# A change to a kernel

A Trainium2 kernel in Tile for eight cores. Each change is traced through the code before it is run; then its result is given, and at the end why.

## The inputs

From the reference program:

~~~python
kernel_name = 'mk_decoder_postln_d1_seqx_r8_ae8476'
~~~

The reference program's inputs, by name, type and shape, before any split over the cores:

~~~text
x: bfloat16 [16, 56, 128]
ctx_1024: bfloat16 [16, 1500, 128]
mask_1x1xSxS2_ff0: bfloat16 [1, 1, 56, 1500]
L0_attn_Wq: bfloat16 [128, 128]
L0_attn_bq: bfloat16 [128]
L0_attn_Wk: bfloat16 [128, 128]
L0_attn_bk: bfloat16 [128]
L0_attn_Wv: bfloat16 [128, 128]
L0_attn_bv: bfloat16 [128]
L0_attn_Wo: bfloat16 [128, 128]
L0_attn_bo: bfloat16 [128]
L0_attn_slopes: bfloat16 [16]
L0_xattn_Wq: bfloat16 [128, 128]
L0_xattn_bq: bfloat16 [128]
L0_xattn_Wk: bfloat16 [128, 128]
L0_xattn_bk: bfloat16 [128]
L0_xattn_Wv: bfloat16 [128, 128]
L0_xattn_bv: bfloat16 [128]
L0_xattn_Wo: bfloat16 [128, 128]
L0_xattn_bo: bfloat16 [128]
L0_ffn_shared_w1: bfloat16 [512, 128]
L0_ffn_shared_b1: bfloat16 [512]
L0_ffn_shared_w2: bfloat16 [128, 512]
L0_ffn_shared_b2: bfloat16 [128]
L0_ffn_router_w: bfloat16 [8, 128]
L0_ffn_router_b: bfloat16 [8]
L0_ffn_spec_w1: bfloat16 [8, 512, 128]
L0_ffn_spec_b1: bfloat16 [8, 512]
L0_ffn_spec_w2: bfloat16 [8, 128, 512]
L0_ffn_spec_b2: bfloat16 [8, 128]
~~~

## The kernel

This version passes the check below.

~~~python
import math
import ml_dtypes
import numpy as np
import concourse.bass as bass
import concourse.tile as tile
from concourse import mybir
BF = mybir.dt.bfloat16
F32 = mybir.dt.float32
AF = mybir.ActivationFunctionType
ALU = mybir.AluOpType
AX = mybir.AxisListType
NB = 2
Q = 56
TOK = NB * Q
D = 128
KT = 12
KP = 125
SK = 1500
NE = 8
FF = 512
REM = 12
EPS = 1e-5
GROUPS = [list(range(8))]
CORES = ("core_a", "core_b", "hbm")
def input_shard_spec():
    return {
        "x": (CORES, None, None),
        "ctx_1024": (CORES, None, None),
        "L0_ffn_spec_w1": (CORES, None, None),
        "L0_ffn_spec_w2": (CORES, None, None),
    }
def _tables():
    p = np.arange(128)
    own = ((p[:, None] % 64) // 8 == np.arange(8)[None, :]).astype(np.float32)
    kpos = np.zeros((128, 64), np.float32)
    lim = np.zeros((128, 2), np.float32)
    for base in (0, 64):
        kpos[base, :Q] = np.arange(Q) - (Q - 1)
        kpos[base + 1, :Q] = np.arange(Q)
        lim[base, 1] = 3e38
        lim[base + 1, 0] = -3e38
    m4 = ((p[:, None] % 32) // 8 == np.arange(4)[None, :]).astype(np.float32)
    eq = (p[:, None] % 64 == np.arange(Q)[None, :]).astype(np.float32)
    bt = np.concatenate([np.eye(128, dtype=np.float32), own, kpos, lim, m4, eq], axis=1)
    return bt.astype(ml_dtypes.bfloat16)
LO, HI = 1e-25, 1e20
SLOW = (3, 6, 9, 13, 16, 18)
FOLD = (2, 5, 8, 11)
BURSTS = (3, 7, 11, 15, 19, 21, 23)
ORDER = (tuple(range(KT)), (0, 1, 2, 3, 4, 5, 6, 7, 9, 10, 8, 11))
PARTS = (slice(0, 72), slice(72, TOK))
COUNTS = ((2 * Q, 0, 2, SK // 2), (Q, 2, 2, 32), (128, 4, 4, 224))
def kernel(tc, ins, outs):
    nc = tc.nc
    PE, DVE, ACT, POOL, SP = nc.tensor, nc.vector, nc.scalar, nc.gpsimd, nc.sync
    ins = {k: v[tuple(slice(None) for _ in v.shape)] for k, v in ins.items()}
    out = outs[0][:, :, :]
    bt_np = _tables()
    bt_d = nc.inline_tensor(bt_np, name="bt_tab")
    NBT = bt_np.shape[1]
    with (
        tc.sbuf_pool(name="cst", bufs=1) as cst,
        tc.sbuf_pool(name="wrk", bufs=1) as wrk,
        tc.sbuf_pool(name="prob", bufs=3) as prob,
        tc.manual_schedule(),
    ):
        psA_cm = tc.psum_pool(name="psA", bufs=1)
        psA = psA_cm.__enter__()
        def bank(slot, name, dtype=F32):
            return psA.tile([128, 512] if dtype == F32 else [128, 1024], dtype, name=name, tag=f"a{slot}", bufs=1)
        bt = cst.tile([128, NBT], BF, name="bt")
        x_sb = cst.tile([TOK, D], BF, name="x_sb")
        w1 = [cst.tile([128, D], BF, name=f"w1_{i}") for i in range(4)]
        w2 = [cst.tile([128, D], BF, name=f"w2_{i}") for i in range(4)]
        ctxT = [cst.tile([128, SK], BF, name=f"ctxT{b}") for b in range(NB)]
        ctxr = cst.tile([NB * REM, D], BF, name="ctxr")
        bcol = [cst.tile([128, 1], BF, name=f"bcol{i}") for i in range(6)]
        sl = cst.tile([128, 8], BF, name="sl")
        msk = cst.tile([2 * Q, SK // 2], BF, name="msk")
        mskt = cst.tile([128, len(FOLD) * KP], BF, name="mskt")
        rtw = cst.tile([NE, D], BF, name="rtw")
        shw1 = cst.tile([128, 4, D], BF, name="shw1")
        shw2 = cst.tile([128, FF], BF, name="shw2")
        spw1 = cst.tile([128, 4, D], BF, name="spw1")
        spw2 = cst.tile([128, FF], BF, name="spw2")
        zrow = cst.tile([128, 3, D], BF, name="zrow")
        b2m = cst.tile([128, D], BF, name="b2m")
        b1r = cst.tile([128, D], BF, name="b1r")
        ones = cst.tile([128, 32], BF, name="ones")
        one0 = cst.tile([128, TOK], BF, name="one0")
        epsc = cst.tile([128, 1], F32, name="epsc")
        mhalf = cst.tile([128, 1], F32, name="mhalf")
        xT = wrk.tile([128, NB, 64], BF, name="xT")
        v1 = wrk.tile([128, 16, NB, 9], BF, name="v1")
        combp = wrk.tile([128, 128], BF, name="combp")
        warmer = cst.tile([128, 512], BF, name="warmer")
        SP.dma_start(out=x_sb[:], in_=ins["x"].rearrange("b q d -> (b q) d"))
        ACT.dma_start(out=bt[:], in_=bt_d[:, :])
        SP.dma_start(out=w1[0][:], in_=ins["L0_attn_Wq"])
        ACT.dma_start(out=w1[1][:], in_=ins["L0_attn_Wk"])
        ACT.preload_act_table_set("natural_log_exp_and_others")
        SP.dma_start(out=w1[2][:], in_=ins["L0_attn_Wv"])
        SP.dma_start(out=w2[1][:], in_=ins["L0_xattn_Wk"])
        SP.dma_start_transpose(out=ctxT[0][:, :SK - REM], in_=ins["ctx_1024"][0, :SK - REM])
        ACT.dma_start(out=w1[3][:], in_=ins["L0_attn_Wo"])
        ACT.dma_start(out=w2[2][:], in_=ins["L0_xattn_Wv"])
        SP.dma_start(out=ctxr[:], in_=ins["ctx_1024"][:, SK - REM:])
        SP.dma_start(out=w2[0][:], in_=ins["L0_xattn_Wq"])
        for h in range(2):
            SP.dma_start(out=msk[Q * h:Q * h + Q], in_=ins["mask_1x1xSxS2_ff0"][0, 0, :, SK // 2 * h:SK // 2 * (h + 1)])
        SP.dma_start(out=spw1[:], in_=ins["L0_ffn_spec_w1"][0].rearrange("(c p) d -> p c d", c=4))
        SP.dma_start(out=spw2[:], in_=ins["L0_ffn_spec_w2"][0])
        SP.dma_start_transpose(out=ctxT[1][:, :SK - REM], in_=ins["ctx_1024"][1, :SK - REM])
        SP.dma_start(out=shw1[:], in_=ins["L0_ffn_shared_w1"].rearrange("(c p) d -> p c d", c=4))
        SP.dma_start(out=shw2[:], in_=ins["L0_ffn_shared_w2"])
        SP.dma_start(out=w2[3][:], in_=ins["L0_xattn_Wo"])
        for r in range(2):
            SP.dma_start(out=mskt[64 * r:64 * r + Q].rearrange("q (t k) -> q t k", k=KP),
                         in_=ins["mask_1x1xSxS2_ff0"][0, 0].rearrange("q (t s k) -> q t s k", s=3, k=KP)[:, :, 2])
        def bias_col(i, n):
            POOL.dma_start(out=bcol[i][:], in_=ins[n].unsqueeze(1))
        for r in range(2):
            POOL.dma_start(out=sl[64 * r:64 * r + 64, :],
                           in_=ins["L0_attn_slopes"][8 * r:8 * r + 8].unsqueeze(0).to_broadcast([64, 8]))
        bias_col(0, "L0_attn_bq")
        bias_col(1, "L0_attn_bk")
        bias_col(2, "L0_attn_bv")
        bias_col(3, "L0_xattn_bk")
        DVE.memset(warmer[:], 0.0)
        DVE.memset(zrow[:], 0.0)
        POOL.dma_start(out=zrow[0:1, 0], in_=ins["L0_attn_bo"].unsqueeze(0))
        slr = cst.tile([128, 8, Q], BF, name="slr")
        lim = bt[:, 200:202]
        bias_col(4, "L0_xattn_bq")
        bias_col(5, "L0_xattn_bv")
        DVE.memset(xT[:], 0.0)
        DVE.memset(v1[:], 0.0)
        for b in range(NB):
            DVE.memset(v1[64 * b:64 * b + Q, :, b, 8:9], 1.0)
        DVE.memset(epsc[:], EPS)
        DVE.memset(one0[:], 0.0)
        DVE.memset(one0[0:1, :], 1.0)
        DVE.memset(b1r[:], 0.0)
        DVE.memset(b2m[:], 0.0)
        DVE.memset(combp[:], 0.0)
        DVE.memset(combp[:, 8:9], 1.0)
        DVE.memset(ones[:], 1.0)
        DVE.memset(mhalf[:], -0.5)
        POOL.dma_start(out=zrow[0:1, 1], in_=ins["L0_xattn_bo"].unsqueeze(0))
        POOL.dma_start(out=b2m[0:8], in_=ins["L0_ffn_spec_b2"])
        POOL.dma_start(out=b2m[8:9], in_=ins["L0_ffn_shared_b2"].unsqueeze(0))
        POOL.dma_start(out=zrow[0:1, 2, :NE], in_=ins["L0_ffn_router_b"].unsqueeze(0))
        POOL.dma_start(out=rtw[:], in_=ins["L0_ffn_router_w"])
        POOL.dma_start(out=b1r[0:4], in_=ins["L0_ffn_shared_b1"].rearrange("(c p) -> c p", c=4))
        POOL.dma_start(out=b1r[4:36], in_=ins["L0_ffn_spec_b1"].rearrange("e (c p) -> (e c) p", c=4))
        o = 0
        ident = bt[:, o:o + 128]; o += 128
        own8 = bt[:, o:o + 8]; o += 8
        kpos = bt[:, o:o + 64]; o += 64
        lim = bt[:, o:o + 2]; o += 2
        m4 = bt[:, o:o + 4]; o += 4
        eq = bt[:, o:o + Q]; o += Q
        bv2 = cst.tile([128, TOK], BF, name="bv2")
        POOL.tensor_copy(out=bv2[:], in_=bcol[5][:].to_broadcast([128, TOK]))
        eqr = cst.tile([128, 8, Q], BF, name="eqr")
        POOL.tensor_copy(out=eqr[:], in_=eq.unsqueeze(1).to_broadcast([128, 8, Q]))
        cnt = wrk.tile([128, 8], F32, name="cnt")
        want = wrk.tile([128, 8], F32, name="want")
        raw = wrk.tile([2 * Q, 2], F32, name="raw")
        junk = wrk.tile([128, SK // 2], BF, name="junk")
        POOL.memset(cnt[:], 0.0)
        POOL.memset(want[:], 0.0)
        for p, c, n, v in COUNTS:
            POOL.memset(want[:p, c:c + n], float(v))
        band = cst.tile([128, 36, TOK], BF, name="band")
        for e in range(9):
            POOL.tensor_copy(out=band[:, 4 * e:4 * e + 4],
                             in_=ident[:, 4 * e:4 * e + 4].unsqueeze(2).to_broadcast([128, 4, TOK]))
        def ln_stats(r, name):
            st = wrk.tile([TOK, 6], F32, name=name + "_st")
            mv = wrk.tile([TOK, 2], F32, name=name + "_mv")
            DVE.bn_stats(out=st[:], in_=r)
            DVE.bn_aggr(out=mv[:], in_=st[:])
            return mv
        def rstd_act(mv, name):
            rs = wrk.tile([TOK, 1], F32, name=name + "_rs")
            lv = wrk.tile([TOK, 1], F32, name=name + "_lv")
            ACT.activation(out=lv[:], in_=mv[:, 1:2], func=AF.Ln, bias=epsc[:TOK, 0:1])
            ACT.activation(out=rs[:], in_=lv[:], func=AF.Exp, scale=-0.5)
            return rs
        def normalise(mv, rs, r, o):
            DVE.tensor_scalar(out=o, in0=r, scalar1=mv[:, 0:1], scalar2=rs[:, 0:1], op0=ALU.subtract, op1=ALU.mult)
        def w_T(slot, w, name, evict):
            pt = bank(slot, name + "_p", BF)
            PE.transpose(pt[:, :D], w[:], ident)
            t = cst.tile([128, D], BF, name=name)
            evict(t[:], pt[:, :D])
            return t[:]
        def by_dve(o, i):
            DVE.tensor_copy(out=o, in_=i)
        def by_act(o, i):
            ACT.activation(out=o, in_=i, func=AF.Copy)
        def q_scale(qps, bias, name):
            qs = wrk.tile([128, TOK], BF, name=name + "_s")
            DVE.tensor_scalar(out=qs[:], in0=qps, scalar1=bias, scalar2=1.0 / math.sqrt(8.0), op0=ALU.add, op1=ALU.mult)
            return qs
        def q_block(qs, b, name):
            t = wrk.tile([128, 8, Q], BF, name=f"{name}_{b}")
            DVE.tensor_tensor(out=t[:], in0=qs[:, Q * b:Q * b + Q].unsqueeze(1).to_broadcast([128, 8, Q]),
                              in1=own[:], op=ALU.mult)
            return t
        def warm(slot, n, w=128):
            scratch = bank(slot, "scratch")
            for _ in range(n):
                PE.matmul(scratch[:, :w], warmer[:, :128], warmer[:, :w], start=True, stop=True)
        own = cst.tile([128, 8, Q], BF, name="own")
        k2 = [cst.tile([128, SK], BF, name=f"k2_{b}") for b in range(NB)]
        v2 = [cst.tile([KP, KT, D], BF, name=f"v2_{b}") for b in range(NB)]
        def keys_mm(slot, b, h):
            t = bank(slot, f"pk2_{b}{h}")
            PE.matmul(t[:, :500], wk2T, ctxT[b][:, 500 * h:500 * h + 500], start=True, stop=True)
            return t
        def keys_out(b, h, t):
            ACT.activation(out=k2[b][:, 500 * h:500 * h + 500], in_=t[:, :500], func=AF.Identity, bias=bcol[3][:, 0:1])
        def keys(slot, b, h):
            keys_out(b, h, keys_mm(slot, b, h))
        def values_mm(b, h, t):
            for i in range(4):
                k = 4 * h + i
                PE.matmul(t[:KP, 128 * i:128 * i + 128], ctxT[b][:, KP * k:KP * k + KP], wv2T, start=True, stop=True)
        def values_out(b, h, t):
            DVE.tensor_copy(out=v2[b][:, 4 * h:4 * h + 4].rearrange("p t d -> p (t d)"), in_=t[:KP, :])
        for slot in (0, 1, 2, 4, 5, 3):
            warm(slot, 1, 448)
        px = bank(0, "px", BF)
        PE.transpose(px[:, :TOK], x_sb[:], ident[:TOK, :TOK])
        DVE.tensor_copy(out=xT[:, :, :Q], in_=px[:, :TOK].rearrange("p (b q) -> p b q", b=NB))
        wqT = w_T(1, w1[0], "wqT", by_dve)
        DVE.tensor_copy(out=own[:], in_=own8.unsqueeze(2).to_broadcast([128, 8, Q]))
        warm(7, 3)
        wkT = w_T(2, w1[1], "wkT", by_act)
        xTf = xT[:].rearrange("p b q -> p (b q)")
        pq = bank(4, "pq")
        PE.matmul(pq[:, :128], wqT, xTf, start=True, stop=True)
        warm(7, 3)
        pk = bank(5, "pk")
        PE.matmul(pk[:, :128], wkT, xTf, start=True, stop=True)
        kT = wrk.tile([128, NB, 64], BF, name="kT")
        qs1 = wrk.tile([128, NB, Q], BF, name="qs1")
        DVE.tensor_scalar(out=qs1[:], in0=pq[:, :128].rearrange("p (b q) -> p b q", b=NB)[:, :, :Q], scalar1=bcol[0][:, 0:1],
                          scalar2=1.0 / math.sqrt(8.0), op0=ALU.add, op1=ALU.mult)
        ACT.activation(out=kT[:].rearrange("p b q -> p (b q)"), in_=pk[:, :128], func=AF.Identity, bias=bcol[1][:, 0:1])
        qs1f = qs1[:].rearrange("p b q -> p (b q)")
        qb1 = [q_block(qs1f, b, "qb1") for b in range(NB)]
        DVE.tensor_scalar(out=slr[:], in0=sl[:].unsqueeze(2).to_broadcast([128, 8, Q]), scalar1=lim[:, 0:1],
                          scalar2=lim[:, 1:2], op0=ALU.max, op1=ALU.min)
        wvT = w_T(3, w1[2], "wvT", by_act)
        warm(7, 4)
        s1 = [bank(6 + r, f"s1_{r}") for r in range(2)]
        def self_scores(b):
            for r in range(2):
                PE.matmul(s1[r][64 * b:64 * b + 64, :448], kT[64 * r:64 * r + 64, b],
                          qb1[b][64 * r:64 * r + 64].rearrange("p h q -> p (h q)"), start=True, stop=False)
        self_scores(0)
        self_scores(1)
        for r in range(2):
            for b in range(NB):
                PE.matmul(s1[r][64 * b:64 * b + 64, :448], kpos[64 * r:64 * r + 64, :],
                          slr[64 * r:64 * r + 64].rearrange("p h q -> p (h q)"), start=False, stop=True)
        pv = bank(0, "pv")
        PE.matmul(pv[:, :D], xTf, wvT, start=True, stop=True)
        for b in range(NB):
            DVE.tensor_copy(out=v1[64 * b:64 * b + Q, :, b, 0:8], in_=pv[64 * b:64 * b + Q, :D].rearrange("p (h d) -> p h d", d=8))
        p1 = wrk.tile([128, 2, 8, Q], BF, name="p1")
        for r in range(2):
            ACT.activation(out=p1[:, r].rearrange("p h q -> p (h q)"), in_=s1[r][:, :448], func=AF.Exp)
        wk2T = w_T(1, w2[1], "wk2T", by_dve)
        woT = w_T(2, w1[3], "woT", by_dve)
        warm(5, 2, 448)
        prx = bank(3, "prx", BF)
        PE.transpose(prx[:, :NB * REM], ctxr[:], ident[:NB * REM, :NB * REM])
        for b in range(NB):
            DVE.tensor_copy(out=ctxT[b][:, SK - REM:], in_=prx[:, REM * b:REM * b + REM])
        wv2T = w_T(4, w2[2], "wv2T", by_dve)
        pn = bank(5, "pn")
        for r in range(2):
            for h in range(8):
                e = 8 * r + h
                PE.matmul(pn[:Q, 18 * e:18 * e + 18], p1[:, r, h], v1[:, e].rearrange("p b n -> p (b n)"), start=True, stop=True)
        pn4 = pn[:Q, :288].rearrange("p (h b n) -> p h b n", h=16, b=NB)
        rd1 = wrk.tile([Q, 16, NB], F32, name="rd1")
        DVE.reciprocal(out=rd1[:], in_=pn4[:, :, :, 8])
        on1 = wrk.tile([Q, NB, 16, 8], BF, name="on1")
        DVE.tensor_tensor(out=on1[:].rearrange("p b h d -> p h b d"), in0=pn4[:, :, :, 0:8],
                          in1=rd1[:].unsqueeze(3).to_broadcast([Q, 16, NB, 8]), op=ALU.mult)
        wq2T = w_T(0, w2[0], "wq2T", by_dve)
        keys(6, 0, 0)
        keys(7, 0, 1)
        pot = bank(2, "pot", BF)
        for b in range(NB):
            PE.transpose(pot[:, Q * b:Q * b + Q], on1[:, b].rearrange("p h d -> p (h d)"), ident[:Q, :Q])
        oT = wrk.tile([128, TOK], BF, name="oT")
        DVE.tensor_scalar(out=oT[:], in0=pot[:, :TOK], scalar1=bcol[2][:, 0:1], scalar2=None, op0=ALU.add)
        po1 = bank(3, "po1")
        PE.matmul(po1[:TOK, :D], ident[:TOK, :TOK], x_sb[:], start=True, stop=False)
        PE.matmul(po1[:TOK, :D], one0[:], zrow[:, 0], start=False, stop=False)
        PE.matmul(po1[:TOK, :D], oT[:], woT, start=False, stop=True)
        tk = keys_mm(7, 0, 2)
        tv = [bank(0, "pv2_0")]
        values_mm(0, 0, tv[0])
        mv1 = ln_stats(po1[:TOK, :D], "ln1")
        rs1 = rstd_act(mv1, "ln1")
        r1 = wrk.tile([TOK, D], F32, name="r1")
        DVE.tensor_copy(out=r1[:], in_=po1[:TOK, :D])
        values_out(0, 0, tv[0])
        pm = bank(4, "pm", BF)
        for t in range(KT // 2):
            PE.transpose(pm[:KP, 128 * t:128 * t + 2 * Q], msk[:, KP * t:KP * t + KP], ident[:2 * Q, :2 * Q])
        em = cst.tile([KP, 2, KT // 2, Q], BF, name="em")
        ACT.activation(out=em[:].rearrange("p a t q -> p t a q"),
                       in_=pm[:KP, :768].rearrange("p (t c) -> p t c", t=KT // 2)[:, :, :2 * Q].rearrange("p t (a q) -> p t a q", a=2),
                       func=AF.Exp)
        em = em[:].rearrange("p a t q -> p (a t) q")
        keys_out(0, 2, tk)
        x1b = wrk.tile([TOK, D], BF, name="x1b")
        normalise(mv1, rs1, r1[:], x1b[:])
        tv.append(bank(1, "pv2_1"))
        values_mm(0, 1, tv[1])
        px1 = bank(3, "px1", BF)
        PE.transpose(px1[:, :TOK], x1b[:], ident[:TOK, :TOK])
        x1T = wrk.tile([128, TOK], BF, name="x1T")
        DVE.tensor_copy(out=x1T[:], in_=px1[:, :TOK])
        keys(5, 1, 0)
        pq2 = bank(2, "pq2")
        PE.matmul(pq2[:, :TOK], wq2T, x1T[:], start=True, stop=True)
        qs2 = q_scale(pq2[:, :TOK], bcol[4][:, 0:1], "qb2")
        qb2 = [q_block(qs2, 0, "qb2")]
        mskc = cst.tile([128, len(FOLD) * KP], BF, name="mskc")
        keys(0, 1, 1)
        warm(6, 2, 448)
        values_out(0, 1, tv[1])
        psA_cm.__exit__(None, None, None)
        class Hidden:
            def __init__(self, sfx, reuse):
                self.sfx, self.tiles = sfx, {}
                self.cm = tc.psum_pool(name="psH" + sfx, bufs=1, reuse_waits=reuse)
                self.pool = self.cm.__enter__()
            def bias(self, e, pool=None):
                self.tiles[e] = self.bank(f"ph{e}", pool)
                PE.matmul(self.tiles[e][:, :448], b1r[:], band[:, 4 * e:4 * e + 4].rearrange("p c t -> p (c t)"),
                          start=True, stop=False, skip_group_check=True)
            def bias_by_act(self, e):
                self.tiles[e] = self.bank(f"ph{e}")
                ACT.activation(out=self.tiles[e][:, :448].rearrange("p (c t) -> p c t", t=TOK),
                               in_=late["b1c"][:, 4 * e:4 * e + 4].unsqueeze(2).to_broadcast([128, 4, TOK]), func=AF.Copy)
            def bank(self, name, pool=None, dtype=F32):
                if pool:
                    return pool.tile([128, 512], F32, name=name + self.sfx, tag="sm", bufs=2)
                return self.pool.tile([128, 512] if dtype == F32 else [128, 1024], dtype, name=name + self.sfx, tag="h", bufs=6)
            def close(self):
                self.cm.__exit__(None, None, None)
        def finish(r2, mv2, sfx, fast, hid, smalls):
            rs2 = rstd_act(mv2, "ln2" + sfx)
            ACT.preload_act_table(AF.Gelu_apprx_tanh)
            hp = hid.tiles
            def small(name, dtype=F32):
                return smalls.tile([128, 512] if dtype == F32 else [128, 1024], dtype, name=name, tag="sm", bufs=2)
            def weights(e):
                return sh_w[:] if e == 0 else all_w[:, e - 1]
            hg = {}
            accs2 = [wrk.tile([TOK, D], F32, name=f"acc{i}" + sfx) for i in range(2)]
            def hidden_mm(e):
                for c in range(4):
                    PE.matmul(hp[e][:, TOK * c:TOK * c + TOK], weights(e)[:, 128 * c:128 * c + 128], x2T[:, 0],
                              start=False, stop=(c == 3), skip_group_check=True)
            def hidden_act(e):
                hg[e] = wrk.tile([128, 4, TOK], BF, name=f"hg{e}" + sfx)
                ACT.activation(out=hg[e][:].rearrange("p c t -> p (c t)"), in_=hp[e][:, :448], func=AF.Gelu_apprx_tanh)
            def expert_h(e):
                hidden_mm(e)
                hidden_act(e)
            pys = {}
            def expert_mm(e):
                pys[e] = small("py0" + sfx) if e == 0 else hid.bank(f"py{e}")
                for c in range(4):
                    PE.matmul(pys[e][:TOK, :D], hg[e][:, c], weights(e)[:, FF + 128 * c:FF + 128 * c + 128],
                              start=(c == 0), stop=(c == 3 and e > 0))
            def expert_add(e):
                ys = pys[e][:TOK, :D]
                if e == 0:
                    DVE.tensor_tensor(out=accs2[1][:], in0=ys, in1=accs2[1][:], op=ALU.add)
                elif e == 2:
                    DVE.tensor_scalar(out=accs2[1][:], in0=ys, scalar1=comb[:, 1:2], scalar2=None, op0=ALU.mult)
                else:
                    a = accs2[0 if e in (1, 3, 5, 6, 8) else 1]
                    DVE.scalar_tensor_tensor(out=a[:], in0=ys, scalar=comb[:, e - 1:e], in1=x2[:] if e == 1 else a[:],
                                             op0=ALU.mult, op1=ALU.add)
            def expert_y(e):
                expert_mm(e)
                expert_add(e)
            x2b = wrk.tile([TOK, D], BF, name="x2b" + sfx)
            normalise(mv2, rs2, r2, x2b[:])
            x2 = wrk.tile([TOK, D], F32, name="x2" + sfx)
            POOL.tensor_scalar(out=x2[:], in0=r2, scalar1=mv2[:, 0:1], scalar2=rs2[:, 0:1], op0=ALU.subtract, op1=ALU.mult)
            x2l = wrk.tile([TOK, D], BF, name="x2l" + sfx)
            POOL.tensor_tensor(out=x2l[:], in0=x2[:], in1=x2b[:], op=ALU.subtract)
            px2 = small("px2", BF)
            PE.transpose(px2[:, :TOK], x2b[:], ident[:TOK, :TOK])
            if fast:
                DVE.tensor_reduce(out=total[:], in_=pflag[0:1, :8], axis=AX.X, op=ALU.add)
                DVE.tensor_copy(out=flag[:], in_=total[:])
            hid.bias(6, smalls)
            x2T = wrk.tile([128, 2, TOK], BF, name="x2T" + sfx)
            DVE.tensor_copy(out=x2T[:, 0], in_=px2[:, :TOK])
            if fast:
                load_flag(DVE, POOL)
            expert_h(0)
            if fast:
                cc.wait_inc(recv_w, late["inc_w"], acquire=[all_w[:]])
            expert_h(1)
            px3 = small("px3", BF)
            PE.transpose(px3[:, :TOK], x2l[:], ident[:TOK, :TOK])
            DVE.tensor_copy(out=x2T[:, 1], in_=px3[:, :TOK])
            expert_h(2)
            hidden_mm(3)
            plg = small("plg")
            PE.matmul(plg[:TOK, :NE], one0[:], zrow[:, 2, :NE], start=True, stop=False)
            for i in range(2):
                PE.matmul(plg[:TOK, :NE], x2T[:, i], rtT, start=False, stop=(i == 1))
            lg = wrk.tile([TOK, NE], F32, name="lg" + sfx)
            DVE.tensor_copy(out=lg[:], in_=plg[:TOK, :NE])
            top = wrk.tile([TOK, 8], F32, name="top" + sfx)
            DVE.max(out=top[:], in_=lg[:])
            hm = wrk.tile([TOK, 1], F32, name="hm" + sfx)
            DVE.tensor_scalar(out=hm[:], in0=top[:, 0:1], scalar1=top[:, 1:2], scalar2=-0.5, op0=ALU.add, op1=ALU.mult)
            th = wrk.tile([TOK, NE], F32, name="th" + sfx)
            hid.bias_by_act(7)
            ACT.activation(out=th[:], in_=lg[:], func=AF.Tanh, bias=hm[:, 0:1])
            hidden_act(3)
            DVE.memset(top[:, 2:8], 3e38)
            rep = wrk.tile([TOK, NE], F32, name="rep" + sfx)
            DVE.match_replace(out=rep[:], in_to_replace=top[:], in_values=lg[:], imm_value=3e38)
            selm = wrk.tile([TOK, NE], F32, name="selm" + sfx)
            DVE.tensor_scalar(out=selm[:], in0=rep[:], scalar1=3e38, scalar2=0.5, op0=ALU.is_equal, op1=ALU.mult)
            comb = wrk.tile([TOK, NE], F32, name="comb" + sfx)
            DVE.scalar_tensor_tensor(out=comb[:], in0=th[:], scalar=1.0, in1=selm[:], op0=ALU.add, op1=ALU.mult)
            for e in range(4, 6):
                expert_h(e)
            expert_y(1)
            DVE.tensor_copy(out=combp[:TOK, 0:NE], in_=comb[:])
            expert_y(2)
            expert_h(6)
            expert_h(7)
            expert_mm(0)
            expert_mm(3)
            pct = hid.bank("pct", dtype=BF)
            PE.transpose(pct[:, :TOK], combp[:TOK], ident[:TOK, :TOK])
            combT = wrk.tile([128, TOK], BF, name="combT" + sfx)
            DVE.tensor_copy(out=combT[:], in_=pct[:, :TOK])
            expert_add(3)
            hid.bias(8)
            expert_h(8)
            expert_y(4)
            PE.matmul(pys[0][:TOK, :D], combT[:], b2m[:], start=False, stop=True)
            expert_y(5)
            expert_add(0)
            for e in (6, 7, 8):
                expert_y(e)
            DVE.tensor_tensor(out=accm[:], in0=accs2[0][:], in1=accs2[1][:], op=ALU.add)
            if fast:
                ACT.preload_act_table_set("natural_log_exp_and_others")
                load_flag(ACT, PE, SP)
            st3 = wrk.tile([TOK, 6], F32, name="st3" + sfx)
            DVE.bn_stats(out=st3[:], in_=accm[:])
            DVE.bn_aggr(out=mv3[:], in_=st3[:])
            ACT.activation(out=lv3[:], in_=mv3[:, 1:2], func=AF.Ln, bias=epsc[:TOK, 0:1])
            ACT.activation(out=rs3[:], in_=lv3[:], func=AF.Exp, scale=-0.5)
            hid.close()
        def project(po, xb, xl, un, ready):
            PE.matmul(po[:TOK, :D], one0[:], zrow[:, 1], start=True, stop=False)
            PE.matmul(po[:TOK, :D], bv2[:], wo2T, start=False, stop=False)
            for t in (xb, xl):
                PE.matmul(po[:TOK, :D], ident[:TOK, :TOK], t[:], start=False, stop=False)
            for j in range(4):
                if j % 2 == 0:
                    ready(j)
                PE.matmul(po[:TOK, :D], un[:, j].rearrange("p b q -> p (b q)"), w2m[:, j], start=False, stop=(j == 3))
        psM_cm = tc.psum_pool(name="psM", bufs=1, reuse_waits="tile")
        psM = psM_cm.__enter__()
        psS_cm = tc.psum_pool(name="psS", bufs=1, reuse_waits="tile")
        psS = psS_cm.__enter__()
        un2 = wrk.tile([128, 4, NB, Q], BF, name="un2")
        NS = NB * KT
        probs, accs = {}, {}
        FOLDED = [KT * b + ORDER[b].index(t) for b in range(NB) for t in FOLD][2:]
        def scores(i):
            b, t = i // KT, ORDER[i // KT][i % KT]
            s2 = psS.tile([128, 2, 512], F32, name=f"s2_{i}", tag="sc", bufs=3)
            for r in range(2):
                if i in FOLDED:
                    f = FOLD.index(t)
                    PE.matmul(s2[:KP, r, :448], mskc[64 * r:64 * r + Q, KP * f:KP * f + KP],
                              eqr[64 * r:64 * r + Q].rearrange("p h q -> p (h q)"), start=True, stop=False)
            for r in range(2):
                PE.matmul(s2[:KP, r, :448], k2[b][64 * r:64 * r + 64, KP * t:KP * t + KP],
                          qb2[b][64 * r:64 * r + 64].rearrange("p h q -> p (h q)"), start=i not in FOLDED, stop=True)
            p2 = prob.tile([KP, 2, 448], BF, name="p2", bufs=9)
            ACT.activation(out=p2[:], in_=s2[:KP, :, :448], func=AF.Exp)
            probs[i] = p2
        def masked(i):
            t = ORDER[i // KT][i % KT]
            if i in FOLDED:
                return
            p3 = prob.tile([KP, 2, 448], BF, name="p3", bufs=9)
            eng = POOL if i in SLOW else DVE
            eng.tensor_tensor(out=p3[:].rearrange("p r (h q) -> p (r h) q", q=Q),
                              in0=probs[i][:].rearrange("p r (h q) -> p (r h) q", q=Q),
                              in1=em[:, t].unsqueeze(1).to_broadcast([KP, 16, Q]), op=ALU.mult)
            probs[i] = p3
        done = {0: 0, 1: 0}
        def pv_tile(i):
            b, t = i // KT, ORDER[i // KT][i % KT]
            if done[b] == 0:
                accs[b] = psM.tile([128, 512], F32, name=f"a2_{b}", tag="sm", bufs=2)
            acc, p = accs[b], probs.pop(i)
            for k in range(2):
                for g in range(4):
                    cs = slice((g % 2) * 224, (g % 2) * 224 + 224)
                    lhs = v2[b][:, t, 32 * g:32 * g + 32] if k == 0 else ones[:KP, :32]
                    PE.matmul(acc[32 * g:32 * g + 32, 224 * k:224 * k + 224], lhs, p[:, g // 2, cs],
                              start=(done[b] == 0 and k == 0), stop=(done[b] == KT - 1), skip_group_check=True)
            done[b] += 1
        own_w = cst.tile([128, 2 * FF], BF, name="own_w")
        sh_w = cst.tile([128, 2 * FF], BF, name="sh_w")
        all_w = cst.tile([128, NE, 2 * FF], BF, name="all_w")
        ally = [wrk.tile([p.stop - p.start >> 1, 8, 2, D], BF, name=f"ally{p.start}") for p in PARTS]
        yb = wrk.tile([TOK, D], BF, name="yb")
        accm = wrk.tile([TOK, D], F32, name="accm")
        mv3 = wrk.tile([TOK, 2], F32, name="mv3")
        rs3 = wrk.tile([TOK, 1], F32, name="rs3")
        lv3 = wrk.tile([TOK, 1], F32, name="lv3")
        DVE.tensor_copy(out=all_w[0:1, 0, 0:1], in_=ctxT[0][0:1, 0:1])
        DVE.tensor_copy(out=all_w[0:1, 0, 0:1], in_=ctxT[1][0:1, 0:1])
        cc_cm = tc.collective(replica_groups=GROUPS, shared_outs=[all_w[:]] + [a[:] for a in ally], sems=3)
        cc = cc_cm.__enter__()
        recv_w, *recv_y = cc.sems
        late = {}
        def spare(name, dtype=F32):
            return psM.tile([128, 512] if dtype == F32 else [128, 1024], dtype, name=name, tag="sm", bufs=2)
        def expert_T(a, c2, dst, nm):
            pt = spare("pt_" + nm, BF)
            for c in range(4):
                PE.transpose(pt[:, 128 * c:128 * c + 128], a[:, c], ident)
                PE.transpose(pt[:, FF + 128 * c:FF + 128 * c + 128], c2[:, 128 * c:128 * c + 128], ident)
            DVE.tensor_copy(out=dst[:], in_=pt[:])
        def late_values(b, h):
            t = spare(f"pvl_{b}{h}")
            values_mm(b, h, t)
            values_out(b, h, t)
        def late_keys(b, h):
            t = spare(f"pkl_{b}{h}")
            PE.matmul(t[:, :500], wk2T, ctxT[b][:, 500 * h:500 * h + 500], start=True, stop=True)
            DVE.tensor_scalar(out=k2[b][:, 500 * h:500 * h + 500], in0=t[:, :500], scalar1=bcol[3][:, 0:1],
                              scalar2=None, op0=ALU.add)
        def small_weights():
            pt = spare("pt_w", BF)
            PE.transpose(pt[:, :NE], rtw[:], ident[:NE, :NE])
            PE.transpose(pt[:, 128:256], w2[3][:], ident)
            PE.transpose(pt[:, 256:292], b1r[:36], ident[:36, :36])
            late["b1c"] = cst.tile([128, 36], BF, name="b1c")
            DVE.tensor_copy(out=late["b1c"][:], in_=pt[:, 256:292])
            late["w"] = t = cst.tile([128, 256], BF, name="rt_wo2")
            DVE.tensor_copy(out=t[:, :NE], in_=pt[:, :NE])
            DVE.tensor_copy(out=t[:, 128:], in_=pt[:, 128:256])
            m4f = cst.tile([128, 4], F32, name="m4f")
            DVE.tensor_copy(out=m4f[:], in_=m4)
            late["wm"] = w2m = cst.tile([128, 4, D], BF, name="w2m")
            for j in range(4):
                POOL.tensor_scalar(out=w2m[:, j], in0=t[:, 128:], scalar1=m4f[:, j:j + 1], scalar2=1.0,
                                   op0=ALU.mult, op1=ALU.mult)
        def count(eng, x, v, op, o):
            p, w = x.shape
            eng.tensor_scalar(out=junk[:p, :w], in0=x, scalar1=v, scalar2=None, op0=op, op1=ALU.add, accum_out=o)
        def check_mask(i):
            v, op, o = ((20.0, ALU.is_le, cnt[:2 * Q, 0:1]), (-40.0, ALU.is_ge, raw[:, 0:1]),
                        (-1000.0, ALU.is_le, raw[:, 1:2]))[i]
            count(DVE, msk[:], v, op, o)
            if i == 2:
                POOL.tensor_tensor(out=cnt[:2 * Q, 1:2], in0=raw[:, 0:1], in1=raw[:, 1:2], op=ALU.add)
        def check_rows(eng, c, rd):
            p = rd.shape[0]
            count(eng, rd, HI, ALU.is_le, cnt[:p, c:c + 1])
            count(eng, rd, LO, ALU.is_ge, cnt[:p, c + 1:c + 2])
        off = wrk.tile([128, 8], BF, name="off")
        flag = wrk.tile([1, 1], mybir.dt.int32, name="flag")
        total = wrk.tile([1, 1], F32, name="total")
        def share():
            expert_T(spw1, spw2, own_w, "sp")
            late["inc_w"] = cc.remote_dma_broadcast_einops(all_w[:], own_w[:], remote_sem=recv_w,
                                                           repeat="R p f -> S p R f")
        def residual():
            x1 = wrk.tile([TOK, D], F32, name="x1")
            POOL.tensor_scalar(out=x1[:], in0=r1[:], scalar1=mv1[:, 0:1], scalar2=rs1[:, 0:1],
                               op0=ALU.subtract, op1=ALU.mult)
            late["x1l"] = x1l = wrk.tile([TOK, D], BF, name="x1l")
            POOL.tensor_tensor(out=x1l[:], in0=x1[:], in1=x1b[:], op=ALU.subtract)
        def inverse(c):
            DVE.reciprocal(out=rd2[0][:, 56 * c:56 * c + 56], in_=accs[0][:, 224 + 56 * c:224 + 56 * c + 56])
        def clamp_mask():
            for r in range(2):
                DVE.tensor_scalar(out=mskc[64 * r:64 * r + Q], in0=mskt[64 * r:64 * r + Q], scalar1=-3e38, scalar2=None, op0=ALU.max)
        beside = {
            0: [lambda: expert_T(shw1, shw2, sh_w, "sh")],
            2: [lambda: late_keys(1, 2), clamp_mask],
            3: [share],
            5: [lambda: late_values(0, 2)],
            6: [lambda: qb2.append(q_block(qs2, 1, "qb2")), lambda: check_mask(1)],
            8: [lambda: late_values(1, 0), lambda: check_mask(0)],
            10: [small_weights],
            12: [lambda: late_values(1, 1)],
            14: [lambda: late_values(1, 2)],
            16: [lambda: inverse(0)],
            17: [lambda: check_mask(2), lambda: check_rows(DVE, 2, rd1[:].rearrange("p h b -> p (h b)")), lambda: inverse(1)],
            18: [lambda: inverse(2)],
            20: [residual, lambda: inverse(3), lambda: scale_rows(0)],
        }
        rd2 = [wrk.tile([128, 224], F32, name=f"rd2_{b}") for b in range(NB)]
        def scale_rows(b, js=slice(0, 4)):
            c = slice(56 * js.start, 56 * js.stop)
            DVE.tensor_tensor(out=un2[:, js, b], in0=accs[b][:, c].rearrange("p (j q) -> p j q", q=Q),
                              in1=rd2[b][:, c].rearrange("p (j q) -> p j q", q=Q), op=ALU.mult)
        waiting = []
        scores(0)
        scores(1)
        scores(2)
        for i in range(NS):
            if 0 < i and i + 2 < NS:
                scores(i + 2)
            for f in beside.get(i, ()):
                f()
            masked(i)
            waiting.append(i)
            if i in BURSTS:
                for j in [j for j in waiting if j + (5 if j in SLOW else 2) <= i]:
                    pv_tile(j)
                    waiting.remove(j)
        psS_cm.__exit__(None, None, None)
        hid = Hidden("", "tile")
        assert waiting == [NS - 2, NS - 1], waiting
        pv_tile(NS - 2)
        pv_tile(NS - 1)
        for e in range(3):
            hid.bias(e)
        check_rows(DVE, 4, rd2[0][:])
        ld2 = wrk.tile([128, 224], F32, name="ld2")
        halves = [slice(112 * h, 112 * h + 112) for h in range(2)]
        for c in halves:
            ACT.activation(out=ld2[:, c], in_=accs[1][:, 224 + c.start:224 + c.stop], func=AF.Ln)
        for c in halves:
            ACT.activation(out=rd2[1][:, c], in_=ld2[:, c], func=AF.Exp, scale=-1.0)
        po2 = psM.tile([128, 512], F32, name="po2", tag="sm", bufs=2)
        wo2T, rtT, w2m = late["w"][:, 128:], late["w"][:, :NE], late["wm"]
        project(po2, x1b, late["x1l"], un2, lambda j: scale_rows(1, slice(j, j + 2)))
        count(DVE, rd2[1][:], HI, ALU.is_le, cnt[:, 6:7])
        for e in range(3, 6):
            hid.bias(e)
        mv2 = ln_stats(po2[:TOK, :D], "ln2")
        r2 = wrk.tile([TOK, D], F32, name="r2")
        DVE.tensor_copy(out=r2[:], in_=po2[:TOK, :D])
        count(DVE, ld2[:], -math.log(LO), ALU.is_le, cnt[:, 7:8])
        DVE.tensor_tensor(out=off[:], in0=cnt[:], in1=want[:], op=ALU.not_equal)
        pflag = psM.tile([128, 512], F32, name="pflag", tag="sm", bufs=2)
        PE.matmul(pflag[:32, :8], ones[:, :32], off[:], start=True, stop=True)
        def with_maximum():
            psB_cm = tc.psum_pool(name="psB", bufs=8)
            psB = psB_cm.__enter__()
            def pb(name, dtype=F32):
                return psB.tile([128, 512] if dtype == F32 else [128, 1024], dtype, name=name, tag="b", bufs=8)
            mskf = wrk.tile([128, SK], BF, name="mskf")
            identf = wrk.tile([128, 128], F32, name="identf")
            DVE.tensor_copy(out=identf[:], in_=ident)
            rows = wrk.tile([128, 128], BF, name="rows")
            DVE.memset(rows[:], 0.0)
            shift = wrk.tile([128, NB, 896], BF, name="shift")
            DVE.memset(shift[:], 0.0)
            for r in range(2):
                DVE.memset(rows[64 * r:64 * r + 3], 1.0)
                SP.dma_start(out=mskf[64 * r:64 * r + Q], in_=ins["mask_1x1xSxS2_ff0"][0, 0])
                DVE.tensor_scalar(out=mskf[64 * r:64 * r + Q], in0=mskf[64 * r:64 * r + Q], scalar1=-3e38,
                                  scalar2=None, op0=ALU.max)
            def set_shift(mx, p, parts, nm):
                pt = [pb(f"pt{nm}{i}") for i in range(2)]
                for j in range(7):
                    PE.transpose(pt[j // 4][:, 128 * (j % 4):128 * (j % 4) + p], mx[:, 128 * j:128 * j + 128], identf[:p, :p])
                for b, (lo, hi) in parts.items():
                    m7 = wrk.tile([128, 7], F32, name=f"m7{nm}{b}")
                    for i, n in ((0, 4), (1, 3)):
                        DVE.tensor_reduce(out=m7[:, 4 * i:4 * i + n], axis=AX.X, op=ALU.max,
                                          in_=pt[i][:, :].rearrange("p (j k) -> p j k", k=128)[:, :n, lo:hi])
                    DVE.tensor_scalar(out=m7[:], in0=m7[:], scalar1=-1.0, scalar2=None, op0=ALU.mult)
                    pieces = wrk.tile([128, 3, 7], BF, name=f"pieces{nm}{b}")
                    for i in range(3):
                        DVE.tensor_copy(out=pieces[:, i], in_=m7[:])
                        if i < 2:
                            DVE.tensor_tensor(out=m7[:], in0=m7[:], in1=pieces[:, i], op=ALU.subtract)
                    pr = pb(f"pr{nm}{b}", BF)
                    PE.transpose(pr[:21, :128], pieces[:].rearrange("p i j -> p (i j)"), ident)
                    flat = wrk.tile([21, 128], BF, name=f"flat{nm}{b}")
                    DVE.tensor_copy(out=flat[:], in_=pr[:21, :128])
                    hop = nc.dram_tensor(f"hop_{nm}{b}", [3, 896], BF)
                    SP.dma_start(out=hop[:, :].rearrange("i (j k) -> (i j) k", j=7), in_=flat[:])
                    for r in range(2):
                        SP.dma_start(out=shift[64 * r:64 * r + 3, b], in_=hop[:, :])
            def self_f(name, last):
                s = [pb(f"{name}{r}") for r in range(2)]
                for r in range(2):
                    for b in range(NB):
                        PE.matmul(s[r][64 * b:64 * b + 64, :448], kT[64 * r:64 * r + 64, b],
                                  qb1[b][64 * r:64 * r + 64].rearrange("p h q -> p (h q)"), start=True, stop=False)
                        PE.matmul(s[r][64 * b:64 * b + 64, :448], kpos[64 * r:64 * r + 64, :],
                                  slr[64 * r:64 * r + 64].rearrange("p h q -> p (h q)"), start=False, stop=not last)
                        if last:
                            PE.matmul(s[r][64 * b:64 * b + 64, :448], rows[64 * r:64 * r + 64, :64],
                                      shift[64 * r:64 * r + 64, b, 448 * r:448 * r + 448], start=False, stop=True)
                return s
            s = self_f("sa", False)
            mxs = wrk.tile([128, 2, 448], F32, name="mxs")
            for r in range(2):
                DVE.tensor_copy(out=mxs[:, r], in_=s[r][:, :448])
            set_shift(mxs[:].rearrange("p r c -> p (r c)"), 128, {b: (64 * b, 64 * b + Q) for b in range(NB)}, "s")
            s = self_f("sb", True)
            pf = wrk.tile([128, 2, 8, Q], BF, name="pf")
            for r in range(2):
                ACT.activation(out=pf[:, r].rearrange("p h q -> p (h q)"), in_=s[r][:, :448], func=AF.Exp)
            pn = pb("pnf")
            for e in range(16):
                PE.matmul(pn[:Q, 18 * e:18 * e + 18], pf[:, e // 8, e % 8], v1[:, e].rearrange("p b n -> p (b n)"),
                          start=True, stop=True)
            pn4 = pn[:Q, :288].rearrange("p (h b n) -> p h b n", h=16, b=NB)
            rdf = wrk.tile([Q, 16, NB], F32, name="rdf")
            DVE.reciprocal(out=rdf[:], in_=pn4[:, :, :, 8])
            onf = wrk.tile([Q, NB, 16, 8], BF, name="onf")
            DVE.tensor_tensor(out=onf[:].rearrange("p b h d -> p h b d"), in0=pn4[:, :, :, 0:8],
                              in1=rdf[:].unsqueeze(3).to_broadcast([Q, 16, NB, 8]), op=ALU.mult)
            pot = pb("potf", BF)
            for b in range(NB):
                PE.transpose(pot[:, Q * b:Q * b + Q], onf[:, b].rearrange("p h d -> p (h d)"), ident[:Q, :Q])
            oTf = wrk.tile([128, TOK], BF, name="oTf")
            DVE.tensor_scalar(out=oTf[:], in0=pot[:, :TOK], scalar1=bcol[2][:, 0:1], scalar2=None, op0=ALU.add)
            po = pb("pof")
            PE.matmul(po[:TOK, :D], ident[:TOK, :TOK], x_sb[:], start=True, stop=False)
            PE.matmul(po[:TOK, :D], one0[:], zrow[:, 0], start=False, stop=False)
            PE.matmul(po[:TOK, :D], oTf[:], woT, start=False, stop=True)
            mv = ln_stats(po[:TOK, :D], "ln1f")
            rs = rstd_act(mv, "ln1f")
            xb, xl = (wrk.tile([TOK, D], BF, name=n) for n in ("x1bf", "x1lf"))
            xf = wrk.tile([TOK, D], F32, name="x1f")
            normalise(mv, rs, po[:TOK, :D], xb[:])
            normalise(mv, rs, po[:TOK, :D], xf[:])
            DVE.tensor_tensor(out=xl[:], in0=xf[:], in1=xb[:], op=ALU.subtract)
            pxf = pb("pxf", BF)
            PE.transpose(pxf[:, :TOK], xb[:], ident[:TOK, :TOK])
            xTf = wrk.tile([128, TOK], BF, name="xTf")
            DVE.tensor_copy(out=xTf[:], in_=pxf[:, :TOK])
            pqf = pb("pqf")
            PE.matmul(pqf[:, :TOK], wq2T, xTf[:], start=True, stop=True)
            qsf = q_scale(pqf[:, :TOK], bcol[4][:, 0:1], "qf")
            qbf = [q_block(qsf, b, "qbf") for b in range(NB)]
            unf = wrk.tile([128, 4, NB, Q], BF, name="unf")
            def cross_f(b, t, r, last):
                s = pb(f"sc{b}{t}{r}{last}")
                PE.matmul(s[:KP, :448], k2[b][64 * r:64 * r + 64, KP * t:KP * t + KP],
                          qbf[b][64 * r:64 * r + 64].rearrange("p h q -> p (h q)"), start=True, stop=False)
                PE.matmul(s[:KP, :448], mskf[64 * r:64 * r + Q, KP * t:KP * t + KP],
                          eqr[64 * r:64 * r + Q].rearrange("p h q -> p (h q)"), start=False, stop=not last)
                if last:
                    PE.matmul(s[:KP, :448], rows[64 * r:64 * r + 64, :KP],
                              shift[64 * r:64 * r + 64, b, 448 * r:448 * r + 448], start=False, stop=True)
                return s
            for b in range(NB):
                mx = wrk.tile([KP, 2, 448], F32, name=f"mx{b}")
                for t in range(KT):
                    for r in range(2):
                        s = cross_f(b, t, r, False)
                        if t == 0:
                            DVE.tensor_copy(out=mx[:, r], in_=s[:KP, :448])
                        else:
                            DVE.tensor_tensor(out=mx[:, r], in0=s[:KP, :448], in1=mx[:, r], op=ALU.max)
                set_shift(mx[:].rearrange("p r c -> p (r c)"), KP, {b: (0, KP)}, "c")
                acc = pb(f"accf{b}")
                for t in range(KT):
                    pc = prob.tile([KP, 2, 448], BF, name="pcf", bufs=2)
                    for r in range(2):
                        s = cross_f(b, t, r, True)
                        ACT.activation(out=pc[:, r], in_=s[:KP, :448], func=AF.Exp)
                    for i in range(2):
                        for g in range(4):
                            cs = slice((g % 2) * 224, (g % 2) * 224 + 224)
                            lhs = v2[b][:, t, 32 * g:32 * g + 32] if i == 0 else ones[:KP, :32]
                            PE.matmul(acc[32 * g:32 * g + 32, 224 * i:224 * i + 224], lhs, pc[:, g // 2, cs],
                                      start=(t == 0 and i == 0), stop=(t == KT - 1), skip_group_check=True)
                rdc = wrk.tile([128, 224], F32, name=f"rdc{b}")
                DVE.reciprocal(out=rdc[:], in_=acc[:, 224:448])
                DVE.tensor_tensor(out=unf[:, :, b], in0=acc[:, 0:224].rearrange("p (j q) -> p j q", j=4),
                                  in1=rdc[:].rearrange("p (j q) -> p j q", j=4), op=ALU.mult)
            po2f = pb("po2f")
            project(po2f, xb, xl, unf, lambda j: None)
            r2f = wrk.tile([TOK, D], F32, name="r2f")
            DVE.tensor_copy(out=r2f[:], in_=po2f[:TOK, :D])
            psB_cm.__exit__(None, None, None)
            psL_cm = tc.psum_pool(name="psL", bufs=1)
            psL = psL_cm.__enter__()
            hid_f = Hidden("_f", "pool")
            for e in range(6):
                hid_f.bias(e)
            finish(r2f[:], ln_stats(r2f[:], "ln2f"), "_f", False, hid_f, psL)
            psL_cm.__exit__(None, None, None)
        regs = nc.alloc_registers("bad")
        def load_flag(*engines):
            for e in engines:
                e.reg_load(regs[e.engine], flag[0:1, 0:1])
        finish(r2[:], mv2, "", True, hid, psM)
        psM_cm.__exit__(None, None, None)
        bad = nc.snap(regs, donate=True, min_val=0, max_val=1024)
        with tc.If(bad > 0):
            with_maximum()
        normalise(mv3, rs3, accm[:], yb[:])
        inc_y = [cc.remote_dma_broadcast_einops(a[:], yb[p], remote_sem=sem, repeat="R (p j) f -> S p R j f", sizes={"j": 2})
                 for a, p, sem in zip(ally, PARTS, recv_y)]
        for a, sem, inc in zip(ally, recv_y, inc_y):
            cc.wait_inc(sem, inc, acquire=[a[:]])
        cc_cm.__exit__(None, None, None)
        rows = out.rearrange("(r b) q d -> r (b q) d", b=NB)
        for eng, a, p in zip((SP, ACT), ally, PARTS):
            eng.dma_start(out=rows[:, p].rearrange("r (p j) d -> p r (j d)", j=2), in_=a[:].rearrange("p r j d -> p r (j d)"))
~~~

## The check

Each version is built for the chip and then run in the instruction-level simulator with its race detector on. The run must end, and the outputs must be finite and agree with the reference within bounds. A version can fail by a data race, a semaphore race, a deadlock, NaN or inf, wrong values, a read of memory that it has not written, or a refusal by the build. The simulator fills memory that was never written with NaN and refuses most reads of bytes that still belong to an earlier tile. Tile gives a tile its slot at its first write; tiles of one tag take their slots in the order in which the code first writes them, while other ready work may be reordered; a deadlock over slots is found when the kernel is built.

## Change 1, to the kernel above

~~~diff
--- before.py
+++ after.py
@@ -464,17 +464,15 @@
             PE.matmul(pys[0][:TOK, :D], combT[:], b2m[:], start=False, stop=True)
             expert_y(5)
             expert_add(0)
-            for e in (6, 7, 8):
-                expert_y(e)
-            DVE.tensor_tensor(out=accm[:], in0=accs2[0][:], in1=accs2[1][:], op=ALU.add)
+            expert_y(6)
+            DVE.tensor_tensor(out=accs2[0][:], in0=accs2[0][:], in1=accs2[1][:], op=ALU.add)
+            expert_mm(7)
+            expert_mm(8)
+            DVE.scalar_tensor_tensor(out=accm[:], in0=pys[7][:TOK, :D], scalar=comb[:, 6:7], in1=accs2[0][:],
+                                     op0=ALU.mult, op1=ALU.add)
+            ACT.activation(out=y8[:], in_=pys[8][:TOK, :D], func=AF.Copy, scale=comb[:, 7:8])
             if fast:
-                ACT.preload_act_table_set("natural_log_exp_and_others")
                 load_flag(ACT, PE, SP)
-            st3 = wrk.tile([TOK, 6], F32, name="st3" + sfx)
-            DVE.bn_stats(out=st3[:], in_=accm[:])
-            DVE.bn_aggr(out=mv3[:], in_=st3[:])
-            ACT.activation(out=lv3[:], in_=mv3[:, 1:2], func=AF.Ln, bias=epsc[:TOK, 0:1])
-            ACT.activation(out=rs3[:], in_=lv3[:], func=AF.Exp, scale=-0.5)
             hid.close()
         def project(po, xb, xl, un, ready):
             PE.matmul(po[:TOK, :D], one0[:], zrow[:, 1], start=True, stop=False)
@@ -538,7 +536,9 @@
         accm = wrk.tile([TOK, D], F32, name="accm")
         mv3 = wrk.tile([TOK, 2], F32, name="mv3")
         rs3 = wrk.tile([TOK, 1], F32, name="rs3")
-        lv3 = wrk.tile([TOK, 1], F32, name="lv3")
+        y8 = wrk.tile([TOK, D], F32, name="y8")
+        sum3 = wrk.tile([TOK, D], F32, name="sum3")
+        st3 = wrk.tile([TOK, 6], F32, name="st3")
         DVE.tensor_copy(out=all_w[0:1, 0, 0:1], in_=ctxT[0][0:1, 0:1])
         DVE.tensor_copy(out=all_w[0:1, 0, 0:1], in_=ctxT[1][0:1, 0:1])
         cc_cm = tc.collective(replica_groups=GROUPS, shared_outs=[all_w[:]] + [a[:] for a in ally], sems=3)
@@ -672,6 +672,7 @@
         pflag = psM.tile([128, 512], F32, name="pflag", tag="sm", bufs=2)
         PE.matmul(pflag[:32, :8], ones[:, :32], off[:], start=True, stop=True)
         def with_maximum():
+            ACT.preload_act_table_set("natural_log_exp_and_others")
             psB_cm = tc.psum_pool(name="psB", bufs=8)
             psB = psB_cm.__enter__()
             def pb(name, dtype=F32):
@@ -824,7 +825,11 @@
         bad = nc.snap(regs, donate=True, min_val=0, max_val=1024)
         with tc.If(bad > 0):
             with_maximum()
-        normalise(mv3, rs3, accm[:], yb[:])
+        DVE.tensor_tensor(out=sum3[:], in0=accm[:], in1=y8[:], op=ALU.add)
+        DVE.bn_stats(out=st3[:], in_=sum3[:])
+        DVE.bn_aggr(out=mv3[:], in_=st3[:])
+        POOL.tensor_scalar(out=rs3[:], in0=mv3[:, 1:2], scalar1=EPS, scalar2=-0.5, op0=ALU.add, op1=ALU.pow)
+        normalise(mv3, rs3, sum3[:], yb[:])
         inc_y = [cc.remote_dma_broadcast_einops(a[:], yb[p], remote_sem=sem, repeat="R (p j) f -> S p R j f", sizes={"j": 2})
                  for a, p, sem in zip(ally, PARTS, recv_y)]
         for a, sem, inc in zip(ally, recv_y, inc_y):
~~~

### Trace

1. The hunks, in order.
 - `finish`, tail: the loop over experts 6, 7, 8 is split up. `expert_y(6)` stays; `accs2[1]` is folded into `accs2[0]`; `expert_mm(7)` and `expert_mm(8)` run; DVE writes `accm` from `pys[7]`; ACT writes `y8` from `pys[8]`. The `natural_log_exp` preload, the local `st3`, the two statistics instructions and the `Ln`/`Exp` pair are removed. PSUM tag "h" (6 slots) is touched.
 - `wrk`: `lv3` goes; `y8` and `sum3` ([112,128] F32) and a shared `st3` ([112,6] F32) come.
 - `with_maximum`: an ACT table preload becomes its first instruction.
 - After the `If`: DVE adds into `sum3`, takes its statistics into `mv3`; POOL writes `rs3` by add and pow; `normalise` reads `sum3`.

2. Is the sum still complete? In `expert_add`, experts 1, 3, 5, 6, 8 go to `accs2[0]`, and 2, 4, 7 and 0 to `accs2[1]`. At the fold, `accs2[0]` holds x2 (the `in1=x2[:] if e == 1` case) with 1, 3, 5, 6. `accs2[1]` holds 2 (its initialiser), 4 and 0; `expert_add(0)` precedes the fold. The new `accm` adds `pys[7]` times `comb[:, 6:7]`, and `e - 1` for e = 7 is 6. `y8` is `pys[8]` times `comb[:, 7:8]`, again e - 1. `sum3 = accm + y8` therefore holds x2 and every expert once. Only the fp32 addition order differs.

3. Do the PSUM slots still turn over? First writes of tag "h" are ph0 to ph5 (indices 0-5), ph7 (6; ph6 went to `smalls`), py1 (7), py2 (8), py3 (9), pct (10), ph8 (11), py4 (12), py5 (13), py6 (14), py7 (15), py8 (16). With six slots, py7 and py8 can take those of py3, last read by `expert_add(3)`, and pct, last read by the `combT` copy. Both reads come earlier in the code than the matmuls that need the slots. Neither depends on `accm` or `y8`, so issuing both matmul groups before either evacuation closes no cycle. Live at that point are py6, py7, py8 at most along with recently read tiles; each slot is a whole 2 KiB bank.

4. Could ACT and DVE collide in PSUM? DVE reads `pys[7]` while ACT may read `pys[8]`, two tiles of [128,512] F32, each filling a bank. Between two engines, the Trainium skill, PSUM page, raises the collision only for one shared bank and quadrant. Separate banks remove it. The group flags of both are intact too: `start=(c == 0)` and, for e > 0, `stop=(c == 3)`.

5. Are the new operands in `finish` legal? `scalar_tensor_tensor` has one PSUM tensor, an SBUF pointer scalar and an SBUF tensor, the form `expert_add` uses, within the one-PSUM-input limit. The fold has both inputs in SBUF from partition 0, so no quadrant mismatch, and writes exactly over its own `in0` element for element. The ACT copy takes PSUM in, fp32 SBUF out, and an F32 `[112,1]` scale; the ScalarE page gives scale as an immediate or a per-partition pointer operand. `comb` was written by DVE much earlier; ACT gains a cross-engine read of it, which is ordinary tile tracking.

6. Is `Copy` valid under the table then active? `Gelu_apprx_tanh` was preloaded and the switch back is removed. The ScalarE page says copy is a filler in every set, so `y8` is right under the Gelu set. The removed `Ln` and `Exp` were the only later main-path activations needing the other set; after `finish` the main path has only ACT DMA and register work.

7. Does the slow path still have its table? `with_maximum` uses `Exp` in `pf`, `rstd_act` and `pc`. It now starts with the preload of `natural_log_exp_and_others`. Its own call of `finish` does `rstd_act` first and then preloads Gelu, and ends with `Copy`. Both ways out of the `If` leave the Gelu set, and no activation follows. The question closes on `ACT.preload_act_table_set("natural_log_exp_and_others")` at the head of the branch.

8. Are the names bound, and written before read? `finish` refers to `y8` and `accm` as closure names; both are assigned in `kernel` beside `own_w`, before either call. `st3`, `sum3` and `mv3` are used only after the `If`. `lv3` has no printed use left: its two uses were the removed activations. `accm` and `y8` are written in full, 112 by 128, by the main call on every run, so a branch not taken leaves valid data.

9. Is the dependency across the `If` sound? In the main call ACT writes `y8` and DVE writes `accm`; in the branch the same engines write them again, and DVE reads both afterwards. The old code had the same shape: ACT wrote `rs3` and DVE wrote `accm` in both places, with DVE reading after. No wait other than Tile's own belonged to the removed block. The flag is loaded by `load_flag(DVE, POOL)` and by `load_flag(ACT, PE, SP)`, both kept, the second after `y8` on the ACT stream. Nothing that makes `flag` depends on `y8`, so no loop of waits forms.

10. Do pool closings still order the last PSUM reads? `hid.close()` follows the `y8` line in the code, and psB's eight banks are first written later, inside the branch. The last reader of py8 is now ACT rather than DVE; releases depend on all accessors of a tile, so psB's writes wait on that ACT read.

11. Is the POOL instruction legal? `mv3[:, 1:2]` and `rs3` are SBUF, F32, one column, so GpSimd touches no PSUM. The two-op immediate form is in use on POOL in `small_weights` (`scalar2=1.0`, two ops). The new part is `ALU.pow`: the Trainium skill does not say which engines take it. The value is variance plus 1e-5, positive, raised to -0.5, which is the reciprocal root that `Ln` and `Exp` formed. No NaN arises. The pow opcode on GpSimd stays as a residual risk for the build.

12. Are the tail's chains ordered? DVE add, `bn_stats`, `bn_aggr` pass through `sum3`, `st3`, `mv3`; POOL reads `mv3`; `normalise` reads `rs3`. These are tile accesses, and Tile makes the semaphores, same-engine ones included. `yb` is then written once before both broadcasts, as before. SBUF growth is about 1 KiB, with two stats tiles merged and `lv3` gone; no sum is needed.

13. Weighing. The sum is exact, the slots turn over without a cycle, banks are separate, and both paths through the `If` write `accm` and `y8`. The riskiest new access is the read of `y8` after the `If`, closed by the unconditional ACT write in the main call and the like-shaped old `rs3` handoff. The remaining doubt is the build's acceptance of pow on POOL, which no printed line contradicts. The forecast is a pass.

Verdict before the run: it passes the check (chance of passing: 86 in 100).

### Result

The version was refused by the build.

~~~text
AssertionError: tensor_scalar on nc.gpsimd: op0=add and op1=pow must each be one of bypass, add, subtract, mult, max, min, is_equal, is_gt, is_ge, is_le, is_lt, the Pool engine's TENSOR_SCALAR op set (neuron-cc: NCC_IXCG966 "Instruction engine check failed (Pool)"; a bit-vector op pair is a Vector-engine-only form there, NCC_IBIR766). not_equal and the bit-vector ops run on nc.vector.tensor_scalar; divide, pow, mod and abs_max on neither engine's tensor_scalar
~~~

## Trying a fix

Step 11 left this open: the message's `op1=pow` is the second op of the `rs3` line, outside Pool's set and refused on `nc.vector.tensor_scalar` too. A repair needs another reciprocal root; `Ln` and `Exp` on ACT after the `If` supply it, keeping the split sum and late statistics.

~~~diff
--- before.py
+++ after.py
@@ -537,4 +537,5 @@
         mv3 = wrk.tile([TOK, 2], F32, name="mv3")
         rs3 = wrk.tile([TOK, 1], F32, name="rs3")
+        lv3 = wrk.tile([TOK, 1], F32, name="lv3")
         y8 = wrk.tile([TOK, D], F32, name="y8")
         sum3 = wrk.tile([TOK, D], F32, name="sum3")
@@ -826,8 +827,10 @@
         with tc.If(bad > 0):
             with_maximum()
+        ACT.preload_act_table_set("natural_log_exp_and_others")
         DVE.tensor_tensor(out=sum3[:], in0=accm[:], in1=y8[:], op=ALU.add)
         DVE.bn_stats(out=st3[:], in_=sum3[:])
         DVE.bn_aggr(out=mv3[:], in_=st3[:])
-        POOL.tensor_scalar(out=rs3[:], in0=mv3[:, 1:2], scalar1=EPS, scalar2=-0.5, op0=ALU.add, op1=ALU.pow)
+        ACT.activation(out=lv3[:], in_=mv3[:, 1:2], func=AF.Ln, bias=epsc[:TOK, 0:1])
+        ACT.activation(out=rs3[:], in_=lv3[:], func=AF.Exp, scale=-0.5)
         normalise(mv3, rs3, sum3[:], yb[:])
         inc_y = [cc.remote_dma_broadcast_einops(a[:], yb[p], remote_sem=sem, repeat="R (p j) f -> S p R j f", sizes={"j": 2})
~~~

No `pow` is left, and `exp(-0.5 * ln(var + EPS))` is the form the kernel already uses. Both ways out of the `If` leave the Gelu set, so the preload after the join restores the set with `Ln` and `Exp` before either runs. `lv3` costs four bytes a partition. The new risks are the first activations after the `If` and a fault in the untested tail that the refusal hid; neither shows in the code, so a pass is likely. Chance of passing: 88 in 100.

The patched version passed the check.

The run confirms that the build accepts the patched version and that its outputs agree in the simulator; it was not run on a chip. The patch cures the refusal. It gives up part of the change: `Ln`, `Exp` and the table preload return to ACT's tail, now after the `If`. No run tested the preload alone. "`lv3` costs four bytes a partition" counts data only; its padded slot takes 32.

## Why change 1 failed

An instruction takes only the ops in its own engine's set for that instruction, and the assertion that refuses the line gives Pool's set for `tensor_scalar`. Before the change these lines were safe because the power was never taken as an ALU op: ACT formed the reciprocal root with `Ln`, then `Exp` with `scale=-0.5`.

On a chip. The build refuses this version, so no program exists and nothing reaches a chip.

The trace in hindsight. Step 11 reached the right instruction and saw that `ALU.pow` was new, but took the rest of its legality from what it called the two-op immediate form in `small_weights`. There both ops are `mult`, `scalar1` is the pointer `m4f[:, j:j + 1]` and only `scalar2` is an immediate, so that line shows neither a pair of immediates nor this op. The step then left `pow` as residual risk, and step 13 forecast a pass, put at 86 in 100 in the verdict, because "no printed line contradicts" it.

The printed code held a warning. Every other `tensor_scalar`, on either engine, uses only add, subtract, mult, max, min or a comparison. That does not prove a refusal; the op list itself first appears in the message. A safe form was printed too, in `rstd_act`, and the patched version goes back to it.

Step 12's "about 1 KiB" is right: `y8` and `sum3` take 512 bytes each per partition. Its "two stats tiles merged" holds only for the two calls of `finish`.

To carry over. When a change gives a `tensor_scalar` on Pool or Vector an op that no line of the kernel uses in that instruction on that engine, check that op against the set that the engine takes in that instruction; `pow` is refused in `tensor_scalar` on Pool and Vector alike.
